# A change to a kernel

A Trainium2 kernel in raw Bass. Each change is traced through the code before it is run; then its result is given, and at the end why.

## The inputs

From the reference program:

~~~python
kernel_name = 'mk_xattn_seq_d2_seqx_r8_78e5ef'
~~~

The reference program's inputs, by name, type and shape:

~~~text
x: float32 [8, 256, 256]
ctx_2048: float32 [8, 1601, 256]
mask_Bx1xSxS2_ff0: float32 [8, 1, 256, 1601]
L0_xattn_Wq: float32 [256, 256]
L0_xattn_bq: float32 [256]
L0_xattn_Wk: float32 [256, 64]
L0_xattn_bk: float32 [64]
L0_xattn_Wv: float32 [256, 64]
L0_xattn_bv: float32 [64]
L0_xattn_Wo: float32 [256, 256]
L0_xattn_bo: float32 [256]
L0_xattn_gamma: float32 [256]
L0_xattn_beta: float32 [256]
L1_xattn_ln1_w: float32 [256]
L1_xattn_ln1_b: float32 [256]
L1_xattn_ln2_w: float32 [256]
L1_xattn_ln2_b: float32 [256]
L1_xattn_maa_x: float32 [256]
L1_xattn_maa_w1: float32 [256, 160]
L1_xattn_maa_w2: float32 [5, 32, 256]
L1_xattn_maa_stack: float32 [1, 5, 256]
L1_xattn_time_decay: float32 [256]
L1_xattn_td_w1: float32 [256, 64]
L1_xattn_td_w2: float32 [64, 256]
L1_xattn_u: float32 [32, 8, 1]
L1_xattn_Wr: float32 [256, 256]
L1_xattn_Wk: float32 [256, 256]
L1_xattn_Wv: float32 [256, 256]
L1_xattn_Wg: float32 [256, 256]
L1_xattn_Wo: float32 [256, 256]
L1_xattn_gn_w: float32 [256]
L1_xattn_gn_b: float32 [256]
L1_xattn_ffn_maa_k: float32 [256]
L1_xattn_ffn_maa_r: float32 [256]
L1_xattn_Wfk: float32 [256, 256]
L1_xattn_Wfr: float32 [256, 256]
L1_xattn_Wfv: float32 [256, 256]
~~~

## The kernel

This version passes the check below. Parts that the changes do not touch are left out, as marked.

~~~python
from contextlib import ExitStack
from math import prod
import concourse.bass as bass
from concourse import mybir
F32, BF16, I32 = mybir.dt.float32, mybir.dt.bfloat16, mybir.dt.int32
ACT, ALU, AX = mybir.ActivationFunctionType, mybir.AluOpType, mybir.AxisListType
P = 128
B, L, S, E = 8, 256, 1601, 256
NH, KV, HD = 32, 8, 8
G = NH // KV
EC, LC = E // P, L // P
NC = -(-S // P)
# ... lines 13 to 31 left out
T = TB * L
TC = T // P
# ... lines 34 to 47 stand in the diff
        self.sem, self.per = ctx.enter_context(nc.semaphore(name)), per
    def at(self, turn, k=None):
        return turn * self.per + (self.per if k is None else k)
# ... lines 51 to 65 left out
def build(nc, dram, out):
    ctx = ExitStack()
    with ctx:
        def sb(name, shape, dt=F32):
            return ctx.enter_context(nc.sbuf_tensor(name, shape, dt))
        def sig(name, per=1):
            return Signal(ctx, nc, name, per)
        k_st_d = nc.dram_tensor("k_stacked", [B, KV, NR, HD, S], BF16).ap()
        q_st_d = nc.dram_tensor("q_stacked", [B, NH, NR, HD, L], BF16).ap()
# ... lines 75 to 92 left out
        td1 = sb("td1", [P, EC, 64])
        td2 = sb("td2", [64, E])
        wsq = {n: sb("w_" + n, [P, EC, E]) for n in SQUARE_WEIGHTS}
        first_rows = sb("first_rows", [P, EC, B, 2])
        s_init = sb("s_init", [P, EC, B, HD])
# ... lines 98 to 100 left out
        x_t = sb("x_t", [P, EC, L])
# ... lines 102 to 130 left out
        xn = sb("xn", [P, LC, E])
# ... lines 132 to 136 left out
        mix = sb("mix", [P, EC, L])
# ... lines 138 to 140 left out
        xm = [sb(f"xm{n}", [P, EC, L]) for n in range(5)]
        td_h = sb("td_h", [64, L])
        k_c, r_c, g_c = (sb(n, [P, EC, L]) for n in ("k_c", "r_c", "g_c"))
        v_c = sb("v_c", [P, EC, L + 1])
        w_c = sb("w_c", [P, EC, L + 1])
        w_log = sb("w_log", [P, EC, L])
        vs = sb("vs", [P, HD, EC, L + 1])
# ... lines 148 to 151 left out
        g_tanh = mix
        rk, bonus = tmp[0], tmp[1]
        o_c, d_c, d_sq, std_o, og = xm
        xk2, xr2, kk_relu, kk_c = k_c, r_c, tmp[0], xm[0]
        rr_tanh, ff = as_rows(xm[1]), as_rows(xm[2])
        raw_v, raw_g = xm[0], xm[1]
# ... lines 158 to 160 left out
        def bank(n):
            return psum[:, n, :]
        def halves(n):
            return psum[:, n, :].rearrange("p (c l) -> p c l", c=2)
# ... lines 165 to 191 left out
        xn_ready, xt_turned, xa_ready, mix_ready = sig("xn_ready"), sig("xt_turned"), sig("xa_ready"), sig("mix_ready")
        h_done, h_ready = sig("h_done", 2), sig("h_ready", 2)
        xxx_done, xxx_used, xm_ready = sig("xxx_done", 5), sig("xxx_used", 5), sig("xm_ready", 5)
        td1_done, td1_ready, td2_done, w_log_ready, w_ready = (
            sig(n) for n in ("td1_done", "td1_ready", "td2_done", "w_log_ready", "w_ready"))
        k_done, v_done, r_done, g_done = (sig(n, 2) for n in ("k_done", "v_done", "r_done", "g_done"))
        k_ready, v_ready, r_ready, gt_ready, g_ready = (
            sig(n) for n in ("k_ready", "v_ready", "r_ready", "gt_ready", "g_ready"))
# ... lines 200 to 205 stand in the diff
        x1_done, x1_ready, xn2_ready = sig("x1_done", 2), sig("x1_ready"), sig("xn2_ready")
        xt2_turned, xa2_ready, xk2_ready, xr2_ready = (
# ... lines 208 to 215 left out
        def vec(name, c):
            n = CHANNEL_VECTORS.index(name)
            return chan[:, n, c:c + 1]
        def elements(it, lo):
            return [n if lo <= n < lo + B else None for n in (it + 2, it + 1, it, it - 1, it - 2)]
        def late_loads():
# ... lines 222 to 232 left out
            yield td1[:, :, :], c["L1_xattn_td_w1"].rearrange("(c p) n -> p c n", p=P)
            yield td2[:, :], c["L1_xattn_td_w2"]
            for n in ["Wr", "Wk", "Wfk", "Wfr", "Wfv"]:
                yield wsq[n][:, :, :], c[n + "_t"].rearrange("(c p) n -> p c n", p=P)
# ... lines 237 to 241 left out
            for j in range(HD):
                p0 = 32 * (j % 4) + 16 * (j // 4)
                yield wsq["Wo"][p0:p0 + 16, :, :], wo_rows[j]
                yield gn[p0:p0 + 16, :, :], gn_rows[j][:, at_gn:at_gn + 2, :]
            yield first_rows[:, :, :, :], c["first_rows"]
            yield s_init[:, :, :, :], c["s_init"]
# ... lines 248 to 251 left out
        def _(sp):
# ... lines 253 to 258 left out
            def load_mask(a):
                sp.wait_ge(kv_proj.sem, kv_proj.at(a))
                sp.dma_start(ctx_t[:, :, :], dram["mask"][a % B].rearrange("(c p) s -> p c s", p=P))\
                  .then_inc(mask_in.sem, 16)
            def store_k_parts(a):
                sp.wait_ge(k_low.sem, k_low.at(a))
                for r, n in enumerate(K_PARTS):
                    sp.dma_start(k_st_d[a % B][:, r], k_parts[:, n, :]).then_inc(k_out.sem, 16)
# ... lines 267 to 271 left out
            def load_stacks(n, g):
# ... lines 273 to 277 left out
                for half in range(2):
                    k0, p0 = 4 * g + 2 * half, HALF * half
                    sp.dma_start(k_stack[g][p0:p0 + DOT, :, :],
                                 k_st_d[n % B][k0:k0 + 2].rearrange("k r d s -> (r d) k s")).then_inc(stack_in[g].sem, 16)
# ... lines 282 to 291 stand in the diff
                    p0 = HALF * half + DOT
                    sp.dma_start(q_stack[g][p0:p0 + 3, :, :, :].rearrange("p t (u h) l -> p (t u) (h l)", u=2), src[half])\
                      .then_inc(shift_in[g].sem, 16)
# ... lines 295 to 298 left out
            def spread_v(c):
                sp.wait_ge(v_ready.sem, v_ready.at(c))
                if c > 0:
                    sp.wait_ge(gathered.sem, gathered.at(c - 1))
                for j in range(HD):
                    p0 = 32 * (j % 4) + 16 * (j // 4)
                    src = v_c[p0:p0 + 16, :, :].rearrange("p e l -> p (e l)").rearrange("p (a n) -> p a n", a=1)
                    sp.dma_start(vs[:, j, :, :].rearrange("p e l -> p (e l)"), src.broadcast_to([16, HD, EC * (L + 1)]))\
                      .then_inc(spread_in[j].sem, 16)
# ... lines 308 to 325 left out
            def all_turns(lo, general):
# ... lines 327 to 329 left out
                if not general:
                    load_mask(lo)
                    sp.wait_ge(cleared.sem, 1)
                store_k_parts(lo)
                store_q_parts(lo)
# ... lines 335 to 341 stand in the diff
                sp.wait_ge(q_proj.sem, q_proj.at(lo))
                load_ctx(lo + 1)
                load_x_t(lo + 1)
                for it in range(lo, hi + 2):
                    f, a, b, c, d = elements(it, lo)
                    for step in range(STEPS):
                        if general and b is not None:
                            chunk_masks(b, step)
                        if step == 0:
                            if b is not None:
                                load_stacks(b, 1)
# ... lines 353 to 388 stand in the diff
            sp.dma_start(chan[:, :, :], dram["chan"]).then_inc(early_in.sem, 16)
            sp.dma_start(ident[:, :], dram["ident"]).then_inc(early_in.sem, 16)
# ... lines 391 to 403 left out
        def _(pool):
# ... lines 405 to 418 left out
            def split_k(a):
                pool.wait_ge(kv_biased.sem, kv_biased.at(a))
                pool.wait_ge(k_out.sem, k_out.at(a - 1))
                nc.gpsimd.tensor_copy(k_parts[:, 0, :], kv32[0:64, :]).then_inc(k_high.sem, 1)
                pool.wait_ge(k_high.sem, k_high.at(a))
                nc.gpsimd.tensor_tensor(k_rest[:, :], kv32[0:64, :], k_parts[:, 0, :], ALU.subtract).then_inc(k_r1.sem, 1)
                pool.wait_ge(k_r1.sem, k_r1.at(a))
                nc.gpsimd.tensor_copy(k_parts[:, 1, :], k_rest[:, :]).then_inc(k_mid.sem, 1)
                pool.wait_ge(k_mid.sem, k_mid.at(a))
                nc.gpsimd.tensor_tensor(k_parts[:, 2, :], k_rest[:, :], k_parts[:, 1, :], ALU.subtract).then_inc(k_low.sem, 1)
# ... lines 429 to 451 left out
                  .then_inc(xb_ready.sem, 1)
            def mixed(c, n):
# ... lines 454 to 478 stand in the diff
            def prepare():
                pool.wait_ge(late_in.sem, ALL_LATE)
# ... lines 481 to 485 left out
                nc.gpsimd.tensor_scalar(block[:, :, :], block[:, :, :], 1.0 / HD, None, ALU.mult)
                for name, raw in (("Wv", raw_v), ("Wg", raw_g)):
                    for e in range(EC):
                        for m in range(EC):
                            last = nc.gpsimd.tensor_copy(
                                wsq[name][:, e, P * m:P * m + P].rearrange("p (j h) -> p j h", h=32)
# ... lines 492 to 494 left out
            def all_turns(lo):
# ... lines 496 to 498 left out
                for it in range(lo, hi + 2):
                    f, a, b, c, d = elements(it, lo)
# ... lines 501 to 504 left out
                            pool.wait_ge(weighed.sem, weighed.at(b - 1))
                        copy_v(b, 1)
# ... lines 507 to 528 stand in the diff
            nc.gpsimd.memset(eps[:, 0:1], EPS0)
            nc.gpsimd.memset(eps[:, 1:2], EPS1)
# ... lines 531 to 545 left out
        def _(act):
            def project(a):
                act.wait_ge(early_in.sem, early_in.at(0))
                for n, (at, w) in enumerate(PIECE):
                    act.wait_ge(kv_proj.sem, kv_proj.at(a, n + 1))
                    nc.scalar.activation(kv32[:, at:at + w], bank(KV_FIRST[n])[:, 0:w], ACT.Identity, bias=b_kv[:, 0:1])\
# ... lines 552 to 560 left out
            def exp_tile(b, step, t):
# ... lines 562 to 566 left out
                nc.scalar.activation(probs[turn_step % NP][t][0:w, :, :], ps[t][0:w, :, :], ACT.Exp).then_inc(exped.sem, 1)
            def side(step, c, d):
                if d is not None:
                    if step == 6:
                        act.wait_ge(kk_done.sem, kk_done.at(d))
                        nc.scalar.activation(kk_relu[:, :, :], halves(6), ACT.Relu).then_inc(kk_relued.sem, 1)
                        act.wait_ge(kk_relued.sem, kk_relued.at(d))
                        nc.scalar.activation(kk_c[:, :, :], kk_relu[:, :, :], ACT.Square).then_inc(kk_ready.sem, 1)
                    if step == 10:
                        act.wait_ge(rr_done.sem, rr_done.at(d))
                        nc.scalar.activation(rr_tanh, halves(7), ACT.Tanh, scale=0.5).then_inc(rr_ready.sem, 1)
                if c is None:
                    return
                if step == 16:
                    act.wait_ge(h_done.sem, h_done.at(c))
                    nc.scalar.activation(h_a[:, :], bank(5)[:, 0:L], ACT.Tanh).then_inc(h_ready.sem, 1)
# ... lines 583 to 593 stand in the diff
                    nc.scalar.activation(w_c[:, :, 1:L + 1], w_log[:, :, :], ACT.Exp, scale=-1.0).then_inc(w_ready.sem, 1)
                if step == 30:
                    act.wait_ge(g_done.sem, g_done.at(c))
                    nc.scalar.activation(g_tanh[:, :, :], halves(7), ACT.Tanh, scale=0.5).then_inc(gt_ready.sem, 1)
# ... lines 598 to 600 left out
                if step == 42:
                    act.wait_ge(o_var.sem, o_var.at(c))
                    nc.scalar.activation(std_o[:, :, :], halves(5), ACT.Sqrt, bias=eps[:, 1:2]).then_inc(std_ready.sem, 1)
            def all_turns(lo):
                project(lo)
                for it in range(lo, lo + B + 2):
                    f, a, b, c, d = elements(it, lo)
# ... lines 608 to 620 left out
        def _(pe):
            def mm(dst, lhsT, rhs, start=True, stop=True):
                return nc.tensor.matmul(dst, lhsT, rhs, start=start, stop=stop)
            def project_kv(a, n, to):
                at, w = PIECE[n]
                pe.wait_ge(ctx_in[n].sem, ctx_in[n].at(a))
                for e in range(EC):
                    last = mm(bank(to)[:, 0:w], w_kv[:, e, :], ctx_t[:, e, at:at + w], e == 0, e == EC - 1)
                last.then_inc(kv_proj.sem, 1)
            def project_q(a, to):
                pe.wait_ge(xt_in.sem, xt_in.at(a))
                for m in range(EC):
                    for e in range(EC):
                        last = mm(halves(to)[:, m, :], w_q[:, e, P * m:P * m + P], x_t[:, e, :], e == 0, e == EC - 1)
                    last.then_inc(q_proj.sem, 1)
            def turn_v(a, part, to):
                pe.wait_ge(kv_biased.sem, kv_biased.at(a))
                chunks = range(8) if part == 0 else range(8, NC)
                for c in chunks:
                    w = WIDTH[c]
                    last = nc.tensor.transpose(bank(to)[0:w, 64 * (c % 8):64 * (c % 8) + 64], kv32[64:128, P * c:P * c + w],
# ... lines 642 to 667 left out
            def turn_shift(n, g):
                pe.wait_ge(shift_neg[g].sem, shift_neg[g].at(n))
                mm(bank(6)[0:32, 0:P], neg_shift[:, :], ident[:, :]).then_inc(shift_turned[g].sem, 1)
# ... lines 671 to 705 left out
            def turn_rows(x, to, done):
                for e in range(EC):
                    for lc in range(LC):
                        last = nc.tensor.transpose(halves(to)[:, e, P * lc:P * lc + P], x[:, lc, P * e:P * e + P],
                                                   ident[:, :])
                last.then_inc(done.sem, 1)
            def product(weight, x, to, done):
                for m in range(EC):
                    for e in range(EC):
                        last = mm(halves(to)[:, m, :], weight[:, e, P * m:P * m + P], x[:, e, :], e == 0, e == EC - 1)
                last.then_inc(done.sem, 2)
            def product_rows(x, weight, to, done):
                for lc in range(LC):
                    for e in range(EC):
                        last = mm(halves(to)[:, lc, :], x[:, e, P * lc:P * lc + P], weight[:, e, :], e == 0, e == EC - 1)
                last.then_inc(done.sem, 2)
            def mixes(c, pairs):
                for m in range(EC):
                    for f, to in pairs:
                        last = mm(halves(to)[:, m, :], w2[32 * f:32 * f + 32, P * m:P * m + P], h_a[32 * f:32 * f + 32, :])
                last.then_inc(xxx_done.sem, len(pairs))
            def gather(c, part):
                for j in range(4 * part, 4 * part + 4):
                    pe.wait_ge(y_ready.sem, y_ready.at(c, j + 1))
                    p0 = 32 * (j % 4)
                    last = mm(bank(5)[p0:p0 + 32, :], (heads_up if part else heads)[:, :], vs[:, j, :, 0:L],
                              part == 0, part == 1)
                last.then_inc(gathered.sem, 1)
            def score_rows(step, it, lo, general):
                f, a, b, c, d = elements(it, lo)
                if a is not None:
                    if step == (9 if it == lo else 3):
                        if it == lo:
# ... lines 739 to 743 left out
                        turn_v(a, 0, 5 if it == lo else 7)
                    elif step == (11 if it == lo else 7):
# ... lines 746 to 748 left out
                    elif step in A_ROUNDS:
                        r = A_ROUNDS.index(step)
# ... lines 751 to 760 left out
                if b is not None and step in B_ROUNDS:
# ... lines 762 to 770 left out
                        sub_round(b, 1, r)
                    elif r == 3:
# ... lines 773 to 781 stand in the diff
                if d is not None and step == 0:
                    pe.wait_ge(xn2_ready.sem, xn2_ready.at(d))
                    if a is not None:
                        pe.wait_ge(q_scaled.sem, q_scaled.at(a))
                    turn_rows(xn, 7, xt2_turned)
                if c is not None:
# ... lines 788 to 791 left out
                    elif step == 4:
# ... lines 793 to 795 left out
                            pe.wait_ge(prepared.sem, 1)
                        turn_rows(attn, 5, attn_turned)
# ... lines 798 to 806 stand in the diff
                            mm(halves(5)[:, 0, :], w1[:, e, 0:P], mix[:, e, :], e == 0, e == EC - 1)
                        for e in range(EC):
# ... lines 809 to 843 stand in the diff
                        pe.wait_ge(xxx_used.sem, xxx_used.at(c, 5))
                        product(wsq["Wg"], xm[4], 7, g_done)
                    elif step == 30:
                        pe.wait_ge(rk_ready.sem, rk_ready.at(c))
                        mm(bank(6), same[:, :, :], rk[:, :, :]).then_inc(rk_summed.sem, 1)
                    elif step == 36:
# ... lines 850 to 853 left out
                        else:
                            pe.wait_ge(k_ready.sem, k_ready.at(c))
                        gather(c, 0)
                        gather(c, 1)
                    elif step == 38:
# ... lines 859 to 863 left out
                        mm(bank(7), block[:, :, :], o_c[:, :, :]).then_inc(o_mean.sem, 1)
                    elif step == 40:
                        pe.wait_ge(d_squared.sem, d_squared.at(c))
                        mm(bank(5), block[:, :, :], d_sq[:, :, :]).then_inc(o_var.sem, 1)
                    elif step == 46:
# ... lines 869 to 875 left out
                        product_rows(og, wsq["Wo"], 6, x1_done)
                if d is not None:
                    if step == 4:
                        pe.wait_ge(xk2_ready.sem, xk2_ready.at(d))
                        pe.wait_ge(x1_ready.sem, x1_ready.at(d))
                        product(wsq["Wfk"], xk2, 6, kk_done)
                    elif step == 8:
# ... lines 883 to 885 left out
                        product_rows(xr2, wsq["Wfr"], 7, rr_done)
                    elif step == 10:
                        pe.wait_ge(kk_ready.sem, kk_ready.at(d))
# ... lines 889 to 900 stand in the diff
                    elif step == 30:
                        if c is not None:
                            pe.wait_ge(k_ready.sem, k_ready.at(c))
# ... lines 904 to 912 left out
                if c is not None and step == 16:
                    pe.wait_ge(h_ready.sem, h_ready.at(c))
                    if b is not None:
# ... lines 916 to 922 stand in the diff
                            if n == 0:
                                pe.wait_ge(v_kept.sem, v_kept.at(b))
# ... lines 925 to 929 left out
                    elif it == lo and step == 6:
# ... lines 931 to 933 left out
                if f is not None:
                    for n in range(NK):
# ... lines 936 to 947 left out
                        project_kv(f, n, KV_BANK[n])
# ... lines 949 to 968 left out
            def all_turns(lo, general):
                first_projection(lo, general)
                for it in range(lo, lo + B + 2):
                    f, a, b, c, d = elements(it, lo)
                    for step in range(0, STEPS, 2):
# ... lines 974 to 976 left out
                        score_rows(step - 1, it, lo, general)
# ... lines 978 to 987 left out
                            score_tile(b, step + 1, 1, general)
                        score_rows(step, it, lo, general)
# ... lines 990 to 996 stand in the diff
            pe.wait_ge(cleared.sem, 1)
            pe.wait_ge(v_ones.sem, 1)
            zeros = vs[:, 0:2, :, :].rearrange("p j e l -> p (j e l)")
            mm(po, zeros[:, 0:P], zeros[:, P:P + 512]).then_inc(acc_cleared.sem, 1)
# ... lines 1001 to 1007 left out
        def _(dve):
# ... lines 1009 to 1013 left out
            def scale_q(a, at):
# ... lines 1015 to 1017 left out
                for m in range(EC):
                    last = nc.vector.tensor_scalar(q32[:, m, :], halves(at)[:, m, :], vec("bq", m), SCALE, ALU.add, ALU.mult)
                last.then_inc(q_scaled.sem, 1)
            def bias_kv(f, n, at_bank):
                at, w = PIECE[n]
                dve.wait_ge(kv_proj.sem, kv_proj.at(f, n + 1))
                if n == 0:
                    dve.wait_ge(v_turned.sem, v_turned.at(f - 1))
                    dve.wait_ge(k_low.sem, k_low.at(f - 1))
                nc.vector.tensor_scalar(kv32[:, at:at + w], bank(at_bank)[:, 0:w], b_kv[:, 0:1], None, ALU.add)\
                  .then_inc(kv_biased.sem, 1)
            def keep_v(a, part, at):
                dve.wait_ge(v_turned.sem, v_turned.at(a, part + 1))
                if a > 0:
                    dve.wait_ge(v_copied[1].sem, v_copied[1].at(a - 1))
                v = bank(at).rearrange("p (c d) -> p c d", d=KV * HD)
                if part == 0:
# ... lines 1035 to 1039 left out
            def see_mask(a, lc):
                dve.wait_ge(mask_in.sem, mask_in.at(a))
                nc.vector.tensor_reduce(mask_max[:, a, lc:lc + 1], ctx_t[:, lc, :], AX.X, ALU.max,
                                        apply_absolute_value=True).then_inc(mask_seen.sem, 1)
# ... lines 1044 to 1057 left out
            def reduce_step(n, g, r, general):
                if not general:
                    reduce_round(n, g, r)
                elif r == 3:
                    reduce_full(n, g)
# ... lines 1063 to 1088 left out
            def norm_output(b, group, at):
                g, pair = group // 2, group % 2
                dve.wait_ge(o_turned.sem, o_turned.at(b, group + 1))
                t = bank(at).rearrange("p (h c j d) -> p h c j d", h=2, c=LC, d=32)
                den = r_den[:, b % B, group, :]
                link(nc.vector.reciprocal(den.rearrange("p (u j) -> p u j", j=4),
                                          bank(at).rearrange("p (u j d) -> p u j d", j=4, d=32)[:, :, :, HD]))
                if group == 0 and b > 0:
                    dve.wait_ge(attn_turned.sem, attn_turned.at(b - 1))
                for hd in range(2):
                    for lc in range(LC):
                        u = LC * hd + lc
                        last = nc.vector.tensor_tensor(
                            attn[:, lc, P * g:P * g + P].rearrange("p (j h d) -> p j h d", h=G, d=HD)[:, :, 2 * pair + hd, :],
                            t[:, hd, lc, :, 0:HD],
                            den[:, 4 * u:4 * u + 4].rearrange("p (j d) -> p j d", d=1).broadcast_to([P, 4, HD]), ALU.mult)
# ... lines 1105 to 1114 left out
            def scaled_rows(dst, x, c, n):
                dve.wait_ge(rstd_ready.sem, rstd_ready.at(c, n + 1))
                for t in range(LC):
                    last = nc.vector.tensor_scalar(dst[:, t, :], x[:, t, :], moments[:, t, 0:1], rstd[:, t:t + 1],
                                                   ALU.subtract, ALU.mult)
                return last
            def token_differences(n, which, at, w, bias):
                for e in range(EC):
                    last = nc.vector.tensor_scalar(xa[:, e, 1:L + 1], halves(at)[:, e, :], vec(w, e), vec(bias, e),
                                                   ALU.mult, ALU.add)
                last.then_inc((xa_ready if which else xa2_ready).sem, 1)
                link(nc.vector.tensor_copy(xa[:, :, 0], first_rows[:, :, n % B, which]))
                dve.wait_ge((xa_ready if which else xa2_ready).sem, (xa_ready if which else xa2_ready).at(n))
                link(nc.vector.tensor_tensor(sx[:, :, :], xa[:, :, 0:L], xa[:, :, 1:L + 1], ALU.subtract))
            def shift_mix(dst, name, done):
                for e in range(EC):
                    last = nc.vector.scalar_tensor_tensor(dst[:, e, :], sx[:, e, :], vec(name, e), xa[:, e, 1:L + 1],
                                                          ALU.mult, ALU.add)
                last.then_inc(done.sem, 1)
            def mix_of(c, n):
                f = MIX_ORDER[n]
                at = (5, 7, 5, 7, 7)[n]
                dve.wait_ge(xxx_done.sem, xxx_done.at(c, (2, 2, 4, 4, 5)[n]))
                if n >= 2:
                    dve.wait_ge(xm_ready.sem, xm_ready.at(c, n - 1))
                for e in range(EC):
                    last = nc.vector.scalar_tensor_tensor(tmp[n % 2][:, e, :], halves(at)[:, e, :], vec(f"s{f}", e),
# ... lines 1142 to 1150 stand in the diff
            def count_over():
                low = xn[:, :, :].rearrange("p c n -> p (c n)")
# ... lines 1153 to 1160 left out
            def second_half(d):
                dve.wait_ge(xt2_turned.sem, xt2_turned.at(d))
                token_differences(d, 0, 7, "ln2_w", "ln2_b")
                shift_mix(xk2, "ffn_maa_k", xk2_ready)
            def write_out(d):
                dve.wait_ge(rr_ready.sem, rr_ready.at(d))
                dve.wait_ge(ff_done.sem, ff_done.at(d))
                nc.vector.scalar_tensor_tensor(ff, rr_tanh, 1.0, halves(6), ALU.add, ALU.mult).then_inc(ff_used.sem, 1)
# ... lines 1169 to 1171 left out
                nc.vector.scalar_tensor_tensor(y_out[:, :, :], ff, 0.5, x1[:, :, :], ALU.mult, ALU.add)\
                  .then_inc(out_ready.sem, 1)
            def all_turns(lo, general):
# ... lines 1175 to 1186 left out
                if not general:
                    see_mask(lo, 0)
                    see_mask(lo, 1)
                for r in range(4):
                    reduce_step(lo, 0, r, general)
                negate_shift(lo, 0)
                split_shift(lo, 0)
                for it in range(lo, lo + B + 2):
                    f, a, b, c, d = elements(it, lo)
                    if d is not None:
                        scaled_rows(xn, x1, d, 2).then_inc(xn2_ready.sem, 1)
                    if it == lo and a is not None:
                        for n in range(NK):
                            bias_kv(a, n, KV_SECOND[n])
# ... lines 1201 to 1203 left out
                        if not general:
                            see_mask(a, 0)
                            see_mask(a, 1)
                    if c is not None:
                        keep_output(c, 3)
                    if d is not None:
                        dve.wait_ge(xt2_turned.sem, xt2_turned.at(d))
                        token_differences(d, 0, 7, "ln2_w", "ln2_b")
                        shift_mix(xk2, "ffn_maa_k", xk2_ready)
                        shift_mix(xr2, "ffn_maa_r", xr2_ready)
                    if c is not None:
                        norm_output(c, 3, 5)
                    if it > lo and a is not None:
                        keep_v(a, 0, 7)
                    if c is not None:
                        dve.wait_ge(attn_turned.sem, attn_turned.at(c))
                        nc.vector.tensor_copy(attn_t[:, :, :], halves(5)).then_inc(attn_kept.sem, 1)
                        dve.wait_ge(xb_ready.sem, xb_ready.at(c))
                        dve.wait_ge(wo_done.sem, wo_done.at(c))
                        nc.vector.tensor_tensor(x0[:, :, :], halves(5), x_rows[:, :, :], ALU.add).then_inc(x0_ready.sem, 1)
                        dve.wait_ge(x0_ready.sem, x0_ready.at(c))
                        row_moments(x0, c, 0)
                    if it > lo and a is not None:
                        keep_v(a, 1, 6)
                    if c is not None:
                        link(scaled_rows(x0, x0, c, 0))
# ... lines 1230 to 1291 stand in the diff
                        nc.vector.scalar_tensor_tensor(g_c[:, :, :], g_tanh[:, :, :], 1.0, halves(7), ALU.add, ALU.mult)\
                          .then_inc(g_ready.sem, 1)
                        state_pass(c, 5)
                    if b is not None:
                        norm_output(b, 1, 5)
                    if c is not None:
                        dve.wait_ge(v_ready.sem, v_ready.at(c))
                        dve.wait_ge(rk_summed.sem, rk_summed.at(c))
                        nc.vector.tensor_tensor(bonus[:, :, :], halves(6), v_c[:, :, 1:L + 1], ALU.mult)\
                          .then_inc(bonus_ready.sem, 1)
# ... lines 1302 to 1319 stand in the diff
                        dve.wait_ge(gathered.sem, gathered.at(c))
                        dve.wait_ge(bonus_ready.sem, bonus_ready.at(c))
                        nc.vector.tensor_tensor(o_c[:, :, :], halves(5), bonus[:, :, :], ALU.add).then_inc(o_ready.sem, 1)
                        dve.wait_ge(o_ready.sem, o_ready.at(c))
                        dve.wait_ge(o_mean.sem, o_mean.at(c))
                        nc.vector.tensor_tensor(d_c[:, :, :], o_c[:, :, :], halves(7), ALU.subtract).then_inc(d_ready.sem, 1)
                    if b is not None:
                        keep_output(b, 2)
                    if f is not None:
                        bias_kv(f, 2, KV_BANK[2])
                        bias_kv(f, 3, KV_BANK[3])
                    if c is not None:
# ... lines 1332 to 1334 left out
                        link(nc.vector.tensor_tensor(o_c[:, :, :], d_c[:, :, :], std_o[:, :, :], ALU.mult))
                        for e in range(EC):
                            last = nc.vector.tensor_scalar(d_c[:, e, :], o_c[:, e, :], gn[:, 0, e:e + 1], gn[:, 1, e:e + 1],
                                                           ALU.mult, ALU.add)
                        link(last)
                        nc.vector.scalar_tensor_tensor(og[:, :, :], d_c[:, :, :], 0.5, g_c[:, :, :], ALU.mult, ALU.mult)\
# ... lines 1341 to 1343 left out
                    if c is not None:
                        dve.wait_ge(x1_done.sem, x1_done.at(c))
                        nc.vector.tensor_tensor(x1[:, :, :], halves(6), x0[:, :, :], ALU.add).then_inc(x1_ready.sem, 1)
# ... lines 1347 to 1356 left out
            nc.vector.memset(vs[:, 0:2, :, :], 0.0).then_inc(cleared.sem, 1)
# ... lines 1358 to 1365 left out
def kernel(**inputs):
# ... lines 1367 to 1373 left out
    channels = {"bq": a["L0_xattn_bq"], "ln1_w": l1("ln1_w"), "ln1_b": l1("ln1_b"), "ln2_w": l1("ln2_w"),
# ... lines 1375 to 1410 left out
~~~

## The check

Each version is built for the chip and then run in the instruction-level simulator with its race detector on. The run must end, and the outputs must be finite and agree with the reference within bounds. A version can fail by a data race, a semaphore race, a deadlock, NaN or inf, wrong values, a read of memory that it has not written, or a refusal by the build. The simulator fills memory that was never written with NaN and refuses most reads of bytes that still belong to an earlier tile.

## Change 1, to the kernel above

~~~diff
--- before.py
+++ after.py
@@ -34,14 +34,14 @@
 NPAIR = B // TB
 CHANNEL_VECTORS = ["bq", "ln1_w", "ln1_b", "ln2_w", "ln2_b", "maa_x", "s0", "s1", "s2", "s3", "s4",
                    "time_decay", "u", "gn_w", "gn_b", "ffn_maa_k", "ffn_maa_r"]
-MIX_ORDER = [1, 2, 0, 3, 4]
+MIX_ORDER = [2, 1, 0, 3, 4]
 SQUARE_WEIGHTS = ["Wr", "Wk", "Wv", "Wg", "Wo", "Wfk", "Wfr", "Wfv"]
 DIVIDED = (NC + 1, 3 * NC + 1)
 KV_FIRST = (7, 5, 7, 5)
 KV_SECOND = (5, 6, 5, 6)
 KV_BANK = (5, 5, 6, 7)
 KV_STEP = [32, 34, 42, 42]
-A_ROUNDS = [31, 32, 33, 34]
+A_ROUNDS = [32, 33, 34, 35]
 B_ROUNDS = [12, 13, 14, 15]
 class Signal:
     def __init__(self, ctx, nc, name, per=1):
@@ -200,6 +200,7 @@
         rk_ready, rk_summed, bonus_ready = sig("rk_ready"), sig("rk_summed"), sig("bonus_ready")
         spread_in = [sig(f"spread_in{j}", 16) for j in range(HD)]
         a_ready, s_ready, y_ready = sig("a_ready", HD), sig("s_ready", HD), sig("y_ready", HD)
+        s_begun = sig("s_begun", 2)
         gathered = sig("gathered", 2)
         o_ready, o_mean, d_ready, d_squared, o_var, std_ready, og_ready = (
             sig(n) for n in ("o_ready", "o_mean", "d_ready", "d_squared", "o_var", "std_ready", "og_ready"))
@@ -282,10 +283,11 @@
                     sp.dma_start(q_stack[g][p0:p0 + DOT, :, :, :].rearrange("p t h l -> p (t h) l"),
                                  q_st_d[n % B][4 * k0:4 * k0 + 8].rearrange("h r d l -> (r d) h l"))\
                       .then_inc(stack_in[g].sem, 16)
-            def pass_shift(n, g):
+            def shift_to_dram(n, g):
                 sp.wait_ge(shift_split[g].sem, shift_split[g].at(n))
                 sp.dma_start(shift_d[n % B, g].rearrange("t m l -> m t l"), shift_parts[:, :, :])\
                   .then_inc(shift_out[g].sem, 16)
+            def shift_to_stack(n, g):
                 sp.wait_ge(shift_out[g].sem, shift_out[g].at(n))
                 src = shift_d[n % B, g].rearrange("t (u z k) l -> z t u (k l)", z=2, k=4)
                 for half in range(2):
@@ -335,7 +337,8 @@
                 load_stacks(lo, 0)
                 if general:
                     full_masks(lo, 0)
-                pass_shift(lo, 0)
+                shift_to_dram(lo, 0)
+                shift_to_stack(lo, 0)
                 if not general:
                     sp.wait_ge(mask_seen.sem, mask_seen.at(lo))
                 sp.wait_ge(kv_proj.sem, kv_proj.at(lo))
@@ -353,36 +356,36 @@
                             if c is not None:
                                 load_x_rows(c)
                         if step == 8 and a is not None:
-                            if it == lo:
-                                store_k_parts(a)
-                                if not general:
-                                    load_mask(a)
+                            if it == lo and not general:
+                                load_mask(a)
                             store_q_parts(a)
+                            store_k_parts(a)
                         if step == 12 and d is not None and it <= hi:
                             store_out(d)
                         if general and step == 16 and b is not None:
                             full_masks(b, 1)
                         if step == 18 and b is not None:
-                            pass_shift(b, 1)
-                        if step == 18 and f is not None:
+                            shift_to_dram(b, 1)
+                        if step == 20 and c is not None:
+                            spread_v(c)
+                        if step == 20 and b is not None:
+                            shift_to_stack(b, 1)
+                        if step == 22 and f is not None:
                             if not general:
                                 sp.wait_ge(mask_seen.sem, mask_seen.at(a))
                             sp.wait_ge(kv_proj.sem, kv_proj.at(a))
                             sp.wait_ge(q_proj.sem, q_proj.at(a))
                             load_ctx(f)
                             load_x_t(f)
-                        if step == 23 and c is not None:
-                            spread_v(c)
                         if step == 26 and a is not None:
                             load_stacks(a, 0)
-                        if general and step == 35 and a is not None:
+                        if general and step == 36 and a is not None:
                             full_masks(a, 0)
                         if step == 38 and a is not None:
-                            pass_shift(a, 0)
+                            shift_to_dram(a, 0)
+                            shift_to_stack(a, 0)
                         if step == 44 and f is not None and not general:
                             load_mask(f)
-                        if step == 49 and f is not None:
-                            store_k_parts(f)
             sp.dma_start(w_kv[:, :, :], dram["w_kv"].rearrange("(c p) n -> p c n", p=P)).then_inc(early_in.sem, 16)
             sp.dma_start(b_kv[:, :], dram["b_kv"]).then_inc(early_in.sem, 16)
             sp.dma_start(w_q[:, :, :], dram["L0_xattn_Wq"].rearrange("(c p) n -> p c n", p=P)).then_inc(early_in.sem, 16)
@@ -454,25 +457,17 @@
                 pool.wait_ge(xxx_used.sem, xxx_used.at(c, n + 1))
                 nc.gpsimd.tensor_tensor(xm[MIX_ORDER[n]][:, :, :], tmp[n % 2][:, :, :], xa[:, :, 1:L + 1], ALU.add)\
                   .then_inc(xm_ready.sem, 1)
-            def first_state(c, j0):
-                for j in range(j0, j0 + HD // 2):
+            def first_state(c, part):
+                j0, j1 = HD // 2 * part, HD // 2 * (part + 1)
+                for j in range(j0, j1):
                     pool.wait_ge(spread_in[j].sem, spread_in[j].at(c))
-                nc.gpsimd.tensor_copy(vs[:, j0:j0 + HD // 2, :, 0],
-                                      s_init[:, :, c % B, j0:j0 + HD // 2].rearrange("p e j -> p j e"))
-            def key_value(c, j):
-                nc.gpsimd.tensor_tensor(vs[:, j, :, 1:L + 1], k_c[:, :, :], vs[:, j, :, 1:L + 1], ALU.mult)\
-                  .then_inc(a_ready.sem, 1)
+                nc.gpsimd.tensor_copy(vs[:, j0:j1, :, 0], s_init[:, :, c % B, j0:j1].rearrange("p e j -> p j e"))\
+                  .then_inc(s_begun.sem, 1)
             def read_out(c):
-                pool.wait_ge(k_ready.sem, k_ready.at(c))
-                first_state(c, 0)
-                key_value(c, 0)
-                key_value(c, 1)
                 pool.wait_ge(r_ready.sem, r_ready.at(c))
                 for j in range(HD):
-                    if j + 2 == HD // 2:
-                        first_state(c, HD // 2)
-                    if j + 2 < HD:
-                        key_value(c, j + 2)
+                    if j == 2:
+                        first_state(c, 1)
                     pool.wait_ge(s_ready.sem, s_ready.at(c, j + 1))
                     nc.gpsimd.tensor_tensor(vs[:, j, :, 0:L], r_c[:, :, :], vs[:, j, :, 0:L], ALU.mult)\
                       .then_inc(y_ready.sem, 1)
@@ -507,22 +502,21 @@
                     if c is not None:
                         add_bo(c)
                     if a is not None:
-                        if it == lo:
-                            split_k(a)
                         split_q(a)
+                        split_k(a)
                     if c is not None:
                         root(c, 0)
                         root(c, 1)
-                        for n in range(5):
+                        for n in range(4):
                             mixed(c, n)
+                        first_state(c, 0)
+                        mixed(c, 4)
                     if c is not None:
                         read_out(c)
                     if a is not None:
                         pool.wait_ge(v_kept.sem, v_kept.at(a))
                         pool.wait_ge(weighed.sem, weighed.at(b, HALF_STEPS))
                         copy_v(a, 0)
-                    if f is not None:
-                        split_k(f)
                     if it == 0:
                         prepare()
             nc.gpsimd.memset(heads_up[:, 0:16], 0.0)
@@ -583,11 +577,11 @@
                     nc.scalar.activation(h_b[:, :], bank(5)[0:32, L:2 * L], ACT.Tanh).then_inc(h_ready.sem, 1)
                 if step == 20:
                     act.wait_ge(td1_done.sem, td1_done.at(c))
-                    nc.scalar.activation(td_h[:, :], bank(6)[0:64, 0:L], ACT.Tanh).then_inc(td1_ready.sem, 1)
+                    nc.scalar.activation(td_h[:, :], bank(7)[0:64, 0:L], ACT.Tanh).then_inc(td1_ready.sem, 1)
                 if step == 22:
                     act.wait_ge(td2_done.sem, td2_done.at(c))
                     for e in range(EC):
-                        last = nc.scalar.activation(w_log[:, e, :], halves(5)[:, e, :], ACT.Exp, bias=vec("time_decay", e))
+                        last = nc.scalar.activation(w_log[:, e, :], halves(6)[:, e, :], ACT.Exp, bias=vec("time_decay", e))
                     last.then_inc(w_log_ready.sem, 1)
                     act.wait_ge(w_log_ready.sem, w_log_ready.at(c))
                     act.wait_ge(cleared.sem, 1)
@@ -773,9 +767,9 @@
                         full_rounds(b, 1)
                 if c is not None and step == 21:
                     pe.wait_ge(td1_ready.sem, td1_ready.at(c))
-                    pe.wait_ge(xxx_used.sem, xxx_used.at(c, 3))
+                    pe.wait_ge(v_ready.sem, v_ready.at(c))
                     for m in range(EC):
-                        last = mm(halves(5)[:, m, :], td2[:, P * m:P * m + P], td_h[:, :])
+                        last = mm(halves(6)[:, m, :], td2[:, P * m:P * m + P], td_h[:, :])
                     last.then_inc(td2_done.sem, 1)
             def side(step, it, lo, general):
                 f, a, b, c, d = elements(it, lo)
@@ -798,9 +792,6 @@
                     elif step == 6:
                         pe.wait_ge(attn_kept.sem, attn_kept.at(c))
                         product_rows(attn_t, w_o, 5, wo_done)
-                    elif step == 12:
-                        pe.wait_ge(xn_ready.sem, xn_ready.at(c))
-                        turn_rows(xn, 5, xt_turned)
                     elif step == 14:
                         pe.wait_ge(mix_ready.sem, mix_ready.at(c))
                         for e in range(EC):
@@ -809,35 +800,34 @@
                             last = mm(halves(5)[0:32, 1, :], w1[:, e, P:160], mix[:, e, :], e == 0, e == EC - 1)
                         last.then_inc(h_done.sem, 2)
                     elif step == 18:
-                        pe.wait_ge(xxx_used.sem, xxx_used.at(c, 2))
-                        mixes(c, [(0, 5), (3, 7)])
                         pe.wait_ge(xm_ready.sem, xm_ready.at(c, 1))
                         if b is not None:
                             pe.wait_ge(shift_kept[1].sem, shift_kept[1].at(b))
                         elif d is not None:
                             pe.wait_ge(ff_used.sem, ff_used.at(d))
+                        product(wsq["Wv"], xm[2], 6, v_done)
+                        pe.wait_ge(xm_ready.sem, xm_ready.at(c, 2))
+                        pe.wait_ge(xxx_used.sem, xxx_used.at(c, 2))
                         for e in range(EC):
-                            last = mm(bank(6)[0:64, 0:L], td1[:, e, :], xm[1][:, e, :], e == 0, e == EC - 1)
+                            last = mm(bank(7)[0:64, 0:L], td1[:, e, :], xm[1][:, e, :], e == 0, e == EC - 1)
                         last.then_inc(td1_done.sem, 1)
                     elif step == 20:
-                        pe.wait_ge(xm_ready.sem, xm_ready.at(c, 2))
                         pe.wait_ge(td1_ready.sem, td1_ready.at(c))
-                        product(wsq["Wv"], xm[2], 6, v_done)
+                        mixes(c, [(0, 5), (3, 7)])
                     elif step == 22:
+                        pe.wait_ge(xm_ready.sem, xm_ready.at(c, 3))
+                        product(wsq["Wk"], xm[0], 5, k_done)
+                    elif step == 24:
                         pe.wait_ge(xxx_used.sem, xxx_used.at(c, 4))
                         for m in range(EC):
                             last = mm(halves(7)[:, m, :], w2_last[:, P * m:P * m + P], h_b[:, :])
                         last.then_inc(xxx_done.sem, 1)
-                    elif step == 24:
-                        pe.wait_ge(xm_ready.sem, xm_ready.at(c, 3))
-                        pe.wait_ge(w_log_ready.sem, w_log_ready.at(c))
-                        product(wsq["Wk"], xm[0], 5, k_done)
                     elif step == 26:
                         pe.wait_ge(xm_ready.sem, xm_ready.at(c, 4))
                         if b is not None:
                             pe.wait_ge(o_normed.sem, o_normed.at(b, 1))
                         else:
-                            pe.wait_ge(v_ready.sem, v_ready.at(c))
+                            pe.wait_ge(w_log_ready.sem, w_log_ready.at(c))
                         product(wsq["Wr"], xm[3], 6, r_done)
                     elif step == 28:
                         pe.wait_ge(xm_ready.sem, xm_ready.at(c, 5))
@@ -889,12 +879,15 @@
                         if a is not None:
                             pe.wait_ge(v_kept.sem, v_kept.at(a))
                         product_rows(kk_c, wsq["Wfv"], 6, ff_done)
+                if c is not None and step == 10:
+                    pe.wait_ge(xn_ready.sem, xn_ready.at(c))
+                    turn_rows(xn, 5, xt_turned)
                 if b is not None:
                     if step == 16:
                         turn_shift(b, 1)
-                    elif step == 22:
+                    elif step == 24:
                         if c is not None:
-                            pe.wait_ge(v_ready.sem, v_ready.at(c))
+                            pe.wait_ge(w_log_ready.sem, w_log_ready.at(c))
                         else:
                             pe.wait_ge(shift_kept[1].sem, shift_kept[1].at(b))
                         turn_output(b, 0, 6)
@@ -916,7 +909,7 @@
                         pe.wait_ge(sub_reduced[1].sem, sub_reduced[1].at(b))
                     elif d is not None:
                         pe.wait_ge(rr_ready.sem, rr_ready.at(d))
-                    mixes(c, [(1, 5), (2, 7)])
+                    mixes(c, [(2, 5), (1, 7)])
                 if a is not None:
                     if it == lo and step in (2, 4):
                         for n in (step - 2, step - 1):
@@ -990,7 +983,7 @@
                         side(step, it, lo, general)
                         if b is not None and step in DIVIDED:
                             weigh(b, step - 1)
-                        if it == B and step == 10 and not general:
+                        if it == B and step == 8 and not general:
                             pe.wait_ge(over_counted.sem, 1)
                             mm(psum[0:1, 4, 0:1], over[:, 2:3], ones[:, :]).then_inc(over_summed.sem, 1)
             pe.wait_ge(early_in.sem, early_in.at(0))
@@ -1142,9 +1135,13 @@
                                                           sx[:, e, :], ALU.add, ALU.mult)
                 last.then_inc(xxx_used.sem, 1)
             def state_pass(c, j):
+                dve.wait_ge(spread_in[j].sem, spread_in[j].at(c))
+                nc.vector.tensor_tensor(vs[:, j, :, 1:L + 1], k_c[:, :, :], vs[:, j, :, 1:L + 1], ALU.mult)\
+                  .then_inc(a_ready.sem, 1)
                 dve.wait_ge(a_ready.sem, a_ready.at(c, j + 1))
                 if j == 0:
                     dve.wait_ge(w_ready.sem, w_ready.at(c))
+                dve.wait_ge(s_begun.sem, s_begun.at(c, 2 * j // HD + 1))
                 flat = vs[:, j, :, :].rearrange("p e l -> p (e l)")
                 nc.vector.tensor_tensor_scan(flat, w_c[:, :, :].rearrange("p e l -> p (e l)"), flat, 0.0, ALU.mult, ALU.add)\
                   .then_inc(s_ready.sem, 1)
@@ -1230,62 +1227,59 @@
                         link(nc.vector.tensor_tensor(x0[:, :, :], x0[:, :, :], rows[:, 1:2, :].broadcast_to([P, LC, E]), ALU.mult))
                         link(nc.vector.tensor_tensor(x0[:, :, :], x0[:, :, :], rows[:, 2:3, :].broadcast_to([P, LC, E]), ALU.add))
                         row_moments(x0, c, 1)
-                    if it > lo and a is not None and not general:
-                        see_mask(a, 0)
                     if it == B and not general:
                         count_over()
                         raise_flag()
                     if c is not None:
                         scaled_rows(xn, x0, c, 1).then_inc(xn_ready.sem, 1)
+                    if it > lo and a is not None and not general:
+                        see_mask(a, 0)
                     if d is not None:
                         write_out(d)
+                    if c is not None:
+                        dve.wait_ge(xt_turned.sem, xt_turned.at(c))
+                        token_differences(c, 1, 5, "ln1_w", "ln1_b")
+                        shift_mix(mix, "maa_x", mix_ready)
                     if b is not None:
                         reduce_step(b, 1, 0, general)
-                    if c is not None:
-                        dve.wait_ge(xt_turned.sem, xt_turned.at(c))
-                        token_differences(c, 1, 5, "ln1_w", "ln1_b")
+                    if it > lo and a is not None and not general:
+                        see_mask(a, 1)
                     if b is not None:
                         reduce_step(b, 1, 1, general)
                         keep_output(b, 0)
-                    if c is not None:
-                        shift_mix(mix, "maa_x", mix_ready)
-                    if b is not None:
                         reduce_step(b, 1, 2, general)
                         reduce_step(b, 1, 3, general)
                         negate_shift(b, 1)
-                    if it > lo and a is not None and not general:
-                        see_mask(a, 1)
-                    if b is not None:
                         split_shift(b, 1)
                     if c is not None:
-                        for n in range(4):
-                            mix_of(c, n)
+                        mix_of(c, 0)
+                        mix_of(c, 1)
                         dve.wait_ge(v_done.sem, v_done.at(c))
                         if c > 0:
                             for j in range(HD):
                                 dve.wait_ge(spread_in[j].sem, spread_in[j].at(c - 1))
                         nc.vector.tensor_copy(v_c[:, :, 1:L + 1], halves(6)).then_inc(v_ready.sem, 1)
+                        mix_of(c, 2)
+                        mix_of(c, 3)
+                        dve.wait_ge(k_done.sem, k_done.at(c))
+                        nc.vector.tensor_copy(k_c[:, :, :], halves(5)).then_inc(k_ready.sem, 1)
+                        dve.wait_ge(k_ready.sem, k_ready.at(c))
+                        state_pass(c, 0)
                         mix_of(c, 4)
+                        state_pass(c, 1)
                     if b is not None:
                         norm_output(b, 0, 6)
-                    if c is not None:
-                        dve.wait_ge(k_done.sem, k_done.at(c))
-                        nc.vector.tensor_copy(k_c[:, :, :], halves(5)).then_inc(k_ready.sem, 1)
-                        state_pass(c, 0)
-                    if b is not None:
                         keep_output(b, 1)
                     if c is not None:
-                        state_pass(c, 1)
+                        state_pass(c, 2)
                         dve.wait_ge(r_done.sem, r_done.at(c))
                         nc.vector.tensor_copy(r_c[:, :, :], halves(6)).then_inc(r_ready.sem, 1)
                         dve.wait_ge(r_ready.sem, r_ready.at(c))
-                        dve.wait_ge(k_ready.sem, k_ready.at(c))
                         dve.wait_ge(xm_ready.sem, xm_ready.at(c, 5))
                         for e in range(EC):
                             last = nc.vector.scalar_tensor_tensor(rk[:, e, :], r_c[:, e, :], vec("u", e), k_c[:, e, :],
                                                                   ALU.mult, ALU.mult)
                         last.then_inc(rk_ready.sem, 1)
-                        state_pass(c, 2)
                         state_pass(c, 3)
                         state_pass(c, 4)
                         dve.wait_ge(gt_ready.sem, gt_ready.at(c))
@@ -1302,18 +1296,19 @@
                         state_pass(c, 6)
                     if a is not None:
                         reduce_step(a, 0, 0, general)
-                    if c is not None:
-                        state_pass(c, 7)
-                    if a is not None:
-                        reduce_step(a, 0, 1, general)
                     if f is not None:
                         bias_kv(f, 0, KV_BANK[0])
                     if a is not None:
+                        reduce_step(a, 0, 1, general)
+                    if c is not None:
+                        state_pass(c, 7)
+                    if a is not None:
                         reduce_step(a, 0, 2, general)
+                    if f is not None:
+                        bias_kv(f, 1, KV_BANK[1])
+                    if a is not None:
                         reduce_step(a, 0, 3, general)
                         negate_shift(a, 0)
-                    if f is not None:
-                        bias_kv(f, 1, KV_BANK[1])
                     if a is not None:
                         split_shift(a, 0)
                     if c is not None:
~~~

### Trace

1. The hunks in order.
- `MIX_ORDER` becomes [2,1,0,3,4]; `A_ROUNDS` moves to 32..35.
- New semaphore `s_begun`, per 2.
- `pass_shift` is split into `shift_to_dram` and `shift_to_stack`; the prologue calls both.
- SP loop: `store_k_parts(a)` every turn at step 8, none at 49; `spread_v(c)` 23→20; the stack half for b at 20; ctx/x_t loads 18→22; `full_masks(a, 0)` at 36.
- Pool: `first_state` takes a part and increments `s_begun`; `key_value` is gone; `split_k(a)` replaces `split_k(f)`; `first_state(c, 0)` sits before `mixed(c, 4)`.
- ACT: td1 is read from bank 7, w_log from bank 6.
- PE: td2 to bank 6; xn turn at step 10; Wv and td1 at 18, mixes (0,3) at 20, Wk at 22, last mix at 24; `turn_output(b, 0, 6)` at 24; first mixes [(2,5),(1,7)]; `over` at step 8.
- DVE: `state_pass` does the k·v product itself; the turn is reordered.

2. Do mixes and readers agree? `mix_of` uses `at = (5, 7, 5, 7, 7)[n]`. n=0 is f=2 in bank 5, n=1 is f=1 in bank 7: the step 16 pairs. n=2 is f=0 in 5, n=3 is f=3 in 7: step 20. n=4 is `w2_last` in 7. `xxx_done` counts 2, 4, 5 match. `mixed(c,0)` fills xm[2], and Wv waits `xm_ready.at(c, 1)`; td1 reads xm[1] after `xm_ready.at(c, 2)`; Wk reads xm[0] after 3. Agreement holds.

3. Does `mixed(c,0)` overwrite xm[2], which is `ff`, too soon? It waits `xxx_used.at(c, 1)`, incremented by DVE after `write_out(d)`, whose y_out is earlier on the strict FIFO of VectorE, with linked ops in between. xm[1] (`rr_tanh`) is now written later than before. Closed.

4. Bank 5: wo product, x0 add, xn turn at step 10 after `xn_ready` (later than the x0 add), token differences, w1 after `mix_ready`, h read by ACT, mixes after `h_ready`. At step 20 bank 5 is reused with `xxx_used.at(c, 2)` waited at step 18, which covers n=0. Wk goes there after `xm_ready.at(c, 3)`, which implies `xxx_used` 3. `turn_output(b, 1)` waits `k_ready`.

5. Bank 7: td1 waits `xxx_used` 2, so the n=1 read has ended; mixes at 20 wait `td1_ready`, so ACT has ended; the last mix waits `xxx_used` 4; Wg waits 5. No bank conflict.

6. Bank 6: Wv waits `shift_kept` or `ff_used`; td2 waits `v_ready`; `turn_output(b, 0, 6)` waits `w_log_ready.at(c)`; Wr waits `o_normed.at(b, 1)`, or with b None, `w_log_ready`. For c None, `shift_kept[1]`. All handovers are covered.

7. The B rounds' banks are left out. `mix_ready` now precedes `reduce_step(b, 1, 1)`, so a round in bank 5 would lose a guard; printed lines put `turn_shift` in 6 and the `sub_reduced[1]` wait before the step 16 mixes fill banks 5 and 7. Nothing printed shows a bank 5 round; this stays a residual doubt.

8. New `state_pass(c, j)`. Product reads `k_c` after the explicit `k_ready` wait, and vs[:, j] after `spread_in[j].at(c)`. The scan waits `a_ready.at(c, j + 1)`, one increment per j, per 8. `s_begun.at(c, 2 * j // HD + 1)`: j=0..3 gives 2c+1, j=4..7 gives 2c+2. Pool increments once per part, so both counts are reached in order. Two SBUF inputs both start at partition 0.

9. Does Pool's column 0 write race with DVE's product? Pool writes `[..., 0]`, DVE columns 1..L. In e=0 the product covers 1..256, in e=1 258..513; column 0 is 0 and 257. Disjoint words. Column 0 against the spread DMA: `first_state` waits all four `spread_in`. Against the scan: `s_begun`.

10. Cycle in the state chain? DVE: v copy, mix 2, mix 3, k copy, `state_pass(c,0)`. It needs `spread_in` (SP step 20, needs `v_ready` and the previous turn's `gathered`), `w_ready` (ACT 22, needs td2 after `v_ready`), and `s_begun` 1 (Pool after `mixed(c,3)`, needs `xxx_used` 4 from mix 3). All earlier. `state_pass(4)` needs part 1, at Pool's j == 2, needing `r_ready` and `s_ready` 1 and 2: all before state 4 on DVE. PE step 28 needs `xm_ready` 5, from `mix_of(c,4)` after state 0. No cycle.

11. kv32 lifetime. `split_k(a)` now runs one turn after the bias. `bias_kv(f, 0)` waits `k_low.at(f - 1)`, which is a's split, early in this turn, and `v_turned`. At it = lo, a = lo+1; later a = it+1 to the last; every element is split once. `k_out.at(a - 1)` was stored at the previous step 8 or in the prologue. SP stores q then k; Pool splits q then k. `load_stacks(a, 0)` is at 26, after step 8.

12. SP chain. Step 8 at lo loads the mask before stores, so DVE's `see_mask(a)` is served. Step 20 waits `v_ready(c)`, needing PE step 18, nothing later from SP. `shift_to_stack(b,1)` keeps its `shift_out` wait. Step 22 waits `mask_seen.at(a)`, both halves seen before the B rounds end. `load_mask(f)` at 44 waits `kv_proj`.

13. A rounds. PE: r0, kv0 (32), r1, r2, kv1 (34), r3 (with 36). DVE: r0, bias 0, r1, state 7, r2, bias 1, r3. Same order. Gather at 36 needs state 7, already ahead of r2. No wait points backwards.

14. `over` at step 8: at it = B the DVE runs `count_over` and `raise_flag` before `xn_ready`; PE must serve `over_summed` before its `xn_ready` wait, now at step 10. Step 8 does that. Had it stayed at 10 after `side`, a wait cycle was possible. xn as scratch: DVE has waited `xt2_turned`.

15. Other reuse. `tmp[0]` becomes `rk` after `xm_ready.at(c, 5)`. r_c is rewritten next turn after DVE's `gathered` wait. k_c has only DVE readers plus PE's kk product, finished before `ff_done`. w_c is rewritten by ACT after td2, which follows this turn's `v_ready`. v_c waits all `spread_in` of c-1.

16. Weighing: the riskiest new access is DVE's in-place product beside Pool's `first_state`, closed by disjoint columns and the `s_begun` wait before the scan. The deadlock candidates close too. The forecast is a pass, with doubt from the omitted round waits.

Verdict before the run: it passes the check (chance of passing: 83 in 100).

### Result

The version passed the check. It also gave the right result on a Trainium2 chip.

## Why change 1 passed

A near version deadlocked:

~~~text
DeadlockException: Deadlock detected!
simulate(): machine quiescent with 33 timeline(s) still parked — deadlock:
  core 0 I-220: parked on SemWait { wait: SyncWait { sync_type: semaphore, id: 146, ant_name: Some("shift_split0"), wait_mode: sem_ge_imm, wait_value: Some(3), wait_reg: None }, receive_overhead_ns: 0 }
  core 0 I-2260: parked on SemWait { wait: SyncWait { sync_type: semaphore, id: 173, ant_name: Some("xxx_used"), wait_mode: sem_ge_imm, wait_value: Some(5), wait_reg: None }, receive_overhead_ns: 35 }
[cut]
~~~

From that version to this one:

~~~diff
--- before.py
+++ after.py
@@ -465,5 +465,4 @@
                   .then_inc(s_begun.sem, 1)
             def read_out(c):
-                first_state(c, 0)
                 pool.wait_ge(r_ready.sem, r_ready.at(c))
                 for j in range(HD):
@@ -509,6 +508,8 @@
                         root(c, 0)
                         root(c, 1)
-                        for n in range(5):
+                        for n in range(4):
                             mixed(c, n)
+                        first_state(c, 0)
+                        mixed(c, 4)
                     if c is not None:
                         read_out(c)
@@ -983,5 +984,5 @@
                         if b is not None and step in DIVIDED:
                             weigh(b, step - 1)
-                        if it == B and step == 10 and not general:
+                        if it == B and step == 8 and not general:
                             pe.wait_ge(over_counted.sem, 1)
                             mm(psum[0:1, 4, 0:1], over[:, 2:3], ones[:, :]).then_inc(over_summed.sem, 1)
~~~

The riskiest point is the handshake between DVE and Pool in the state chain. DVE runs `state_pass(c, 0)` before `mix_of(c, 4)`, and its scan waits `s_begun.at(c, 2 * j // HD + 1)`. Pool raises `s_begun` in `first_state(c, 0)`, now placed before `mixed(c, 4)`. That call needs only the four spreads, and Pool reaches it after `mixed(c, 3)`, whose `xxx_used` count comes from `mix_of(c, 3)`, earlier on DVE. No wait points back.

In the near version `first_state(c, 0)` opened `read_out`, after all five `mixed` calls. Pool then waits `xxx_used.at(c, 5)`, which only `mix_of(c, 4)` gives, while DVE waits in `state_pass(c, 0)` for `s_begun`. The message fits c = 0. I-2260 on `xxx_used` >= 5 is likely Pool's `mixed(0, 4)`, since PE at step 28 waits `xm_ready` 5 first. I-220 on `shift_split0` >= 3 is likely SP's `shift_to_dram(2, 0)` in the same turn, downstream of the stuck DVE. The printed message is cut and does not show DVE's `s_begun` wait.

The deciding rule comes from the code: an in-order engine must not wait for an increment that another engine issues only behind a wait on the first engine's later instruction.

The trace in hindsight. Step 10 decided it: it placed `s_begun` 1 after `mixed(c,3)` and `mix_of(c,4)` after state 0, the order the near version breaks. Step 14 rests on the left-out bodies of `count_over` and `raise_flag`, and the cycle it fears at step 10 is not run: the near version stopped while c was 0. Step 4's use of bank 5 by `turn_output(b, 1)` and step 7 rest on left-out lines; the pass shows no conflict in the rounds step 7 doubted, and the chip result was right.

To carry over. When one engine's work is moved ahead of an increment that a second engine waits for, check that everything the second engine must signal back for the moved work comes before that wait in its own order.
